# A change to a kernel

A Trainium2 kernel in raw Bass. Each change is traced through the code before it is run; then its result is given, and at the end why.

## The inputs

The reference program's inputs, by name, type and shape:

~~~text
x: float32 [12500, 256]
src: int32 [200000]
dst: int32 [200000]
edge_weight: float32 [200000]
L0_gnn_W: float32 [2, 4, 256, 32]
L0_gnn_b: float32 [2, 4, 32]
L0_gnn_att: float32 [1, 4, 64]
L0_gnn_scale: float32 [2, 4, 32]
L0_gnn_offset: float32 [2, 4, 32]
L1_gnn_W_msg: float32 [512, 256]
L1_gnn_b_msg: float32 [256]
L1_gnn_W_upd: float32 [512, 256]
L1_gnn_b_upd: float32 [256]
L1_gnn_gamma: float32 [256]
L1_gnn_beta: float32 [256]
~~~

## The kernel

This version passes the check below. Parts that the changes do not touch are left out, as marked.

~~~python
import concourse.bass as bass
from concourse import mybir
from contextlib import ExitStack
f32 = mybir.dt.float32
i32 = mybir.dt.int32
bf16 = mybir.dt.bfloat16
ALU = mybir.AluOpType
ACT = mybir.ActivationFunctionType
AX = mybir.AxisListType
N = 12500
E = 200000
NT = 98
# ... lines 13 to 20 left out
NC = 13
NB = 100
LANES = 125
COLS = 16
CAP = 48
PW = 5 * CAP + 2
LROWS = 19
LC = LROWS * 128
ZROW = NT * LROWS
C_ID, C_IO, C_LT, C_PID, C_STEP, C_DUMP = 0, 128, 256, 384, 385, 398
CW = 399
AW = 12032
A_M = 3
A_ROW = A_M + 2
A_BIAS = A_ROW + 3 + 2 + 15 + 1
A_CNT = A_BIAS + 4
A_FLAG = A_CNT + 2
# ... lines 38 to 45 stand in the diff
U_KEYS = {"u0": 4, "u1": 3}
U_EDGE = {"u0": 12, "u1": 12}
U_ROOT = 2 + 16
U_NORM = 7 + U_ROOT
U_X1 = 11 + U_ROOT + U_NORM
U_MID = U_X1 + 2
U_FIN = 5 + 2 * U_NORM
FIRSTS = [(2, c0, min(c0 + 4, NC)) for c0 in range(0, NC, 4)]
TABS = [(kind, c0, min(c0 + 4, NC)) for kind in range(2) for c0 in range(0, NC, 4)]
SHARED = {"b_" + n: ("s_" + m, NB) for n, m in (("hs", "oh"), ("me", "pr"), ("mm", "rk"), ("rc", "L"), ("rv", "F"), ("s2", "O"), ("sc", "lb"),
                                                ("sq", "ev"), ("var", "e2"), ("xc", "eq"), ("z", "or"), ("y", "pay"))}
SHARED.update({"d_xt" + g: ("a_xt" + g, 16 * (13 if g == "0" else 12)) for g in "012"})
# ... lines 58 to 96 left out
def sorting(e, body):
    for j in range(NB + 3):
        body(j, j % 4, j // 4, j < NP)
def uses(i, g, d, u):
    return i + ((g - d) // u + 1)
# ... lines 102 to 107 left out
def gnn(nc, x, xT, src, dst, srcB, dstB, ewB, dst0, W0, b0, att, scale, offset, Wm, bm, Wu, bu, gam, bet, cst, out):
    ctx = ExitStack()
    with ctx:
# ... lines 111 to 113 left out
        def S(name):
            name = SHARED[name][0] if name in SHARED else name
            if name not in sems:
                sems[name] = ctx.enter_context(nc.semaphore("q_" + name))
            return sems[name]
        def base(name):
            return SHARED[name][1] if name in SHARED else 0
        def waitn(e, name, v):
            if not isinstance(v, int) or v > 0:
                e.wait_ge(S(name), v + base(name))
        def dram(name, shape, dt=f32):
            return nc.dram_tensor(name, shape, dt).ap()
        srcT = dram("d_src", (CROWS, 128), i32)
        dstT = dram("d_dst", (CROWS, 128), i32)
        d_tile = dram("d_tile", (NC, 128), i32)
# ... lines 129 to 131 left out
        runs_l = d_l.rearrange("(a b c) -> a b c", b=CAP, c=2)
# ... lines 133 to 141 left out
        big = sb("big", [128, NT + 1, 256])
        tabE = sb("tabE", [128, NGT, 2, 4])
        tabD = sb("tabD", [128, NGT, 4], i32)
        tabN = sb("tabN", [128, NGT, 4])
        tabS = sb("tabS", [128, NGT, 4], i32)
# ... lines 147 to 150 left out
        trow = sb("trow", [NC, 128], i32)
        trowE = sb("trowE", [NC, 128], i32)
        zer = sb("zer", [128, 256])
        flg = sb("flg", [128, 1], i32)
# ... lines 155 to 171 left out
            def take(*shape):
                n = 1
                for s in shape:
                    n *= s
                v = buf[:, at[0]:at[0] + n]
                at[0] += n
                assert at[0] <= buf.shape[1], at[0]
                if len(shape) == 1:
                    return v
                names = "abcd"[:len(shape)]
                return v.rearrange(f"p ({' '.join(names)}) -> p {' '.join(names)}",
                                   **{k: s for k, s in zip(names, shape)})
            return take
        PS = [ctx.enter_context(nc.psum_tensor(f"ps{i}", [128, 512], f32)) for i in range(8)]
        s_const, s_w, s_pad, s_tab, s_dl = (S(n) for n in ("const", "w", "pad", "tab", "dl"))
        s_A = S("A")
        s_Ap, s_At, s_tl = (S(n) for n in ("Ap", "At", "tl"))
# ... lines 189 to 193 left out
        def q2(ap):
            return ap.rearrange("p (a b) -> p a b", a=2)
        def b16(v):
            return v.bitcast(bf16)
        def grid(v, n):
            return v.rearrange("p (a b) -> p a b", b=n)
        take = carve(big[:, :, :].rearrange("p a b -> p (a b)"))
        dst_i = take(1600).bitcast(i32)
        nxt_i = take(1600).bitcast(i32)
        row_i = take(1600).bitcast(i32)
        junk = take(1600)
        junk2 = take(1600)
        brow = take(3, 256)
        bpart = take(3, 256)
        brem = take(3, 256)
        bsum = take(3, 256)
        bbf = take(3, 128).bitcast(bf16)
        gS = take(NC, 128)
        gD = take(NC, 128)
        g13, h13 = (v[:, 0:NC * NT].rearrange("p (a b) -> p a b", a=NC) for v in (junk, junk2))
# ... lines 214 to 220 stand in the diff
        ngb = b16(take(64))
        ltb = b16(take(64))
        take = carve(flat)
        OHS = [b16(take((NT * COLS + 32) // 2)) for _ in range(4)]
        LB = [b16(take(NT // 2)) for _ in range(2)]
        PR = [grid(b16(take(NT * COLS // 2)), NT) for _ in range(2)]
        EQ = [grid(b16(take(120)), COLS - 1) for _ in range(2)]
        RK = grid(b16(take(COLS)), 2)
        OHR = grid(b16(take(CAP * COLS // 2)), CAP)
        PAY = [grid(b16(take(COLS * PW // 2)), PW) for _ in range(2)]
        EV = [take(5 * CAP + 1) for _ in range(2)]
        TK = [take(2 * CAP) for _ in range(2)]
        REC = [take(2 * CAP) for _ in range(4)]
        def ohs(v):
            return v[:, 0:NT * COLS].rearrange("p (c n) -> p c n", n=NT)
        def twos(v):
            return v.rearrange("p c (n t) -> p c n t", t=2)
        take = carve(A)
        padi = take(128).bitcast(i32)
        cnt = take(100)
        before = take(100)
        diag = take(100)
        thr, first, rows, part, lower, flag, wide = (take(1) for _ in range(7))
        ri = take(1).bitcast(i32)
        st, fi, la, nf, bA, bB, dC = (take(100) for _ in range(7))
        st_i, fi_i, la_i, le_i = (take(100).bitcast(i32) for _ in range(4))
        tS, cS, tfl = (take(NC) for _ in range(3))
# ... lines 248 to 261 stand in the diff
        UN = take(2, 128)
        srB = take(1600).bitcast(i32)
        dsB = take(1600).bitcast(i32)
        wB = take(1600)
        take = carve(A, top)
        gR = take(NC, 256)
        wi = take(NS).bitcast(i32)
        sli = take(NS).bitcast(i32)
        gE = take(NC * NT).rearrange("p (a b) -> p a b", a=NC)
        hE = take(NC * NT).rearrange("p (a b) -> p a b", a=NC)
        take = carve(A)
        OH = [take(4, 128) for _ in range(2)]
# ... lines 274 to 283 left out
        def FS(j):
            return q2(PS[1 + j % 2][:, 0:256])
# ... lines 286 to 290 left out
        take = carve(A)
# ... lines 292 to 294 left out
        take = carve(tabE[:, :, :, :].rearrange("p a b c -> p (a b c)"))
# ... lines 296 to 307 left out
        take = carve(big[:, :, :].rearrange("p a b -> p (a b)"))
        uS = take(1600).bitcast(i32)
        uD = take(1600).bitcast(i32)
        uW = take(1600)
        ukf, uct, ufl, udk, uwc = (take(1) for _ in range(5))
        uki, uk2, uix = (take(1).bitcast(i32) for _ in range(3))
# ... lines 314 to 319 left out
        v6 = take(4).bitcast(i32)
        def pair(t, j):
            return t[bass.ds(j * 256, 256), :].rearrange("(b p) c -> p b c", p=128)
# ... lines 323 to 326 left out
        def bc2(ap):
            return ap.unsqueeze(1).to_broadcast([128, 2, ap.shape[1]])
# ... lines 329 to 336 left out
        def done(j, last, lag=0):
            return isinstance(j, int) and not 0 <= j - lag < last
# ... lines 339 to 358 left out
        def _(e):
# ... lines 360 to 364 left out
            e.dma_start(srB[0:LANES, :], srcB).then_inc(S("s_in"), 16)
            e.dma_start(dsB[0:LANES, :], dstB).then_inc(S("s_in"), 16)
            e.dma_start(wB[0:LANES, :], ewB).then_inc(S("s_in"), 16)
# ... lines 368 to 372 left out
            for t, q in ((srcT, zer[:, 0:128].bitcast(i32)), (dstT, padi)):
                e.dma_start(t[1562:1563, 64:128], q[0:1, 0:64]).then_inc(s_tab, 16)
                e.dma_start(t[1563:1664, :], q[0:101, :]).then_inc(s_tab, 16)
            e.dma_start(rows_l[0:14 * 128, :].rearrange("(b p) c -> p b c", p=128),
                        zer[:, :].unsqueeze(1).to_broadcast([128, 14, 256])).then_inc(S("s_lz"), 16)
# ... lines 378 to 390 left out
            e.dma_start(scb[:, :], scale.rearrange("(a o) h d -> a (o h d)", a=1).to_broadcast([128, 256])).then_inc(s_w, 16)
# ... lines 392 to 394 left out
            def loadt(p, buf, j, g):
# ... lines 396 to 399 left out
                else:
                    e.dma_start(buf[g % 4], xT.rearrange("(k p) n -> p k n", p=128)[:, :, bass.ds(j * 256, 256)])\
# ... lines 402 to 410 left out
            def load(j, g, i):
# ... lines 412 to 414 left out
                if q >= 0:
                    waitn(e, "a_gm", q + 1)
                    e.dma_start(pair(d_t, q), TS[q % 4]).then_inc(S(f"a_ts{q % 4}"), 16)
# ... lines 418 to 489 left out
        def _(e):
# ... lines 491 to 494 left out
            e.indirect_dma_start(out=row_i[0:NT + 1, :], out_offset=None, in_=dst.rearrange("(p c) -> p c", p=125),
                                 in_offset=bass.IndirectOffsetOnAxis(ap=ri[0:NT + 1, :], axis=0)).then_inc(S("Ar"), 16)
            e.wait_ge(s_tab, 16 * 8)
            e.wait_ge(s_A, A_CHUNK)
            for k, (t, d) in enumerate(((dstF, gD.bitcast(i32)), (srcF, gS.bitcast(i32)))):
                for cc in range(NC):
                    e.indirect_dma_start(out=d[:, cc, :], out_offset=None, in_=t,
                                         in_offset=bass.IndirectOffsetOnAxis(ap=cI[:, cc:cc + 1], axis=1)).then_inc(S(f"Ag{k}"), 16)
            e.wait_ge(s_w, 16 * 13)
            e.wait_ge(S("s_prep"), S_PREP)
            e.wait_ge(S("s_lz"), 32)
            def sort(j, g, i, a):
                h = g % 2
                if not done(j, NB, 3):
                    q = 1 - h
# ... lines 510 to 525 stand in the diff
                                         in_=rec, in_offset=None).then_inc(S("s_sc"), 16)
            sorting(e, sort)
            e.wait_ge(S("s_sc"), 16 * NB)
            for g in range(4):
                e.wait_ge(S(f"a_ts{g}"), 16 * (13 if g == 0 else 12))
            e.wait_ge(S("tb"), T_CHUNK)
            for cc in range(NC):
                e.indirect_dma_start(out=gR[:, cc, :], out_offset=None, in_=rows_l,
                                     in_offset=bass.IndirectOffsetOnAxis(ap=cIe[:, cc:cc + 1], axis=0)).then_inc(S("tg"), 16)
            e.wait_ge(S("tb"), T_DONE)
            e.wait_ge(s_tl, 64)
            def gath0(j, g, i):
                waitn(e, "e_d", j - 3)
                for k in range(4):
                    e.indirect_dma_start(out=GB[g][:, k, :], out_offset=None, in_=d_t,
                                         in_offset=bass.IndirectOffsetOnAxis(ap=tabD[:, j, k:k + 1], axis=0)).then_inc(S(f"e_g{g}"), 16)
# ... lines 542 to 546 left out
            def gath(j, g, i):
                waitn(e, "f_ag", 2 * (j - 7))
                for k in range(4):
                    e.indirect_dma_start(out=G1[j % 8][:, k, :], out_offset=None, in_=d_p,
                                         in_offset=bass.IndirectOffsetOnAxis(ap=tabS[:, j, k:k + 1], axis=0)).then_inc(S(f"f_g{j % 8}"), 16)
            drive(e, NG, 4, gath)
            finished(e)
            def slow():
                e.dma_start(uS[0:LANES, :], srcB).then_inc(S("u_l"), 16)
                e.dma_start(uD[0:LANES, :], dstB).then_inc(S("u_l"), 16)
                e.dma_start(uW[0:LANES, :], ewB).then_inc(S("u_l"), 16)
                e.dma_start(wm[:, :, 0:256], Wm[0:256, :].rearrange("(k p) n -> p k n", p=128)).then_inc(S("u_l"), 16)
                e.dma_start(wm[:, :, 256:512], Wm[256:512, :].rearrange("(k p) n -> p k n", p=128)).then_inc(S("u_l"), 16)
                e.dma_start(scb[:, :], scale.rearrange("(a o) h d -> a (o h d)", a=1).to_broadcast([128, 256])).then_inc(S("u_l"), 16)
                def clear(j, g, i):
                    for a in (acc0, acc1):
                        e.dma_start(a[bass.ds(j * 128, 128), :], zer[:, :]).then_inc(S("u_z"), 16)
                looped(e, NT + 1, clear)
                e.wait_ge(S("u_z"), 32 * (NT + 1))
                def edges(name, tables, acc):
                    def one(j, g, i):
                        waitn(e, name + "v", j * U_EDGE[name] + U_KEYS[name])
                        go(e)
                        for t, k, o in tables:
                            e.indirect_dma_start(out=o[0:LANES, :], out_offset=None, in_=t,
                                                 in_offset=bass.IndirectOffsetOnAxis(ap=k[0:LANES, :], axis=0)).then_inc(S(name + "g"), 16)
                        waitn(e, name + "v", j * U_EDGE[name] + U_EDGE[name])
                        go(e)
                        e.indirect_dma_start(out=acc, out_offset=bass.IndirectOffsetOnAxis(ap=uix[0:LANES, :], axis=0),
                                             in_=uO[0:LANES, :], in_offset=None, compute_op=ALU.add).then_inc(S(name + "s"), 16)
# ... lines 577 to 579 left out
                def middle(j, g, i):
# ... lines 581 to 583 left out
                    e.dma_start(vA, acc0[bass.ds(j * 128, 128), :]).then_inc(S("u_m"), 16)
                    e.dma_start(vX, d_xp[bass.ds(j * 128, 128), :]).then_inc(S("u_m"), 16)
                    waitn(e, "umv", j * U_MID + U_X1)
                    go(e)
                    e.dma_start(d_x1[bass.ds(j * 128, 128), :], vN).then_inc(S("u_s"), 16)
                    waitn(e, "umv", j * U_MID + U_MID)
                    go(e)
                    e.dma_start(d_p[bass.ds(j * 128, 128), :], vPQ[:, 0:256]).then_inc(S("u_s"), 16)
                    e.dma_start(d_q[bass.ds(j * 128, 128), :], vPQ[:, 256:512]).then_inc(S("u_s"), 16)
# ... lines 593 to 597 left out
                def final(j, g, i):
# ... lines 599 to 601 left out
                    e.dma_start(vA, acc1[bass.ds(j * 128, 128), :]).then_inc(S("u_m"), 16)
                    e.dma_start(vX, d_x1[bass.ds(j * 128, 128), :]).then_inc(S("u_m"), 16)
# ... lines 604 to 607 left out
                    else:
                        e.dma_start(out[bass.ds(j * 128, 128), :], vN).then_inc(S("u_o"), 16)
# ... lines 610 to 613 left out
        def _(e):
            e.wait_ge(s_pad, 3)
            for n, (kind, c0, c1) in enumerate(TABS + FIRSTS):
                e.wait_ge(s_Ap, n + 3)
                v = PS[n % 2][:, 0:(c1 - c0) * 128].rearrange("p (a b) -> p a b", b=4)
                if kind == 0:
                    e.activation(tabN[:, c0 * 32:c1 * 32, :], v, ACT.Copy, scale=-1.0).then_inc(s_At, 1)
                elif kind == 1:
                    e.activation(tabS[:, c0 * 32:c1 * 32, :], v, ACT.Copy).then_inc(s_At, 1)
                else:
                    e.activation(tabK[:, c0 * 32:c1 * 32, :], v, ACT.Copy).then_inc(s_At, 1)
            def sort(j, g, i, a):
                h = g % 2
                if not done(j, NB):
                    waitn(e, "s_L", j + 1)
                    waitn(e, "s_pr", j - 1)
                    e.activation(LB[h][0:LANES, :], PS[h][0:LANES, 0:NT], ACT.Copy).then_inc(S("s_lb"), 1)
                    waitn(e, "s_F", j - 1)
# ... lines 632 to 646 stand in the diff
                    waitn(e, "a_lk", q + 1)
                    for b in range(2):
                        for d in range(4):
# ... lines 650 to 655 stand in the diff
            for t0 in range(0, NT + 1, 11):
                e.activation(big[:, t0:t0 + 11, :], zer[:, :].unsqueeze(1).to_broadcast([128, 11, 256]), ACT.Copy).then_inc(S("e_z"), 1)
            for n, (kind, c0, c1) in enumerate(TABS):
                e.wait_ge(S("tp"), n + 2)
                v = PS[n % 2][:, 0:(c1 - c0) * 128]
                if kind == 0:
                    e.activation(wi[:, c0 * 128:c1 * 128], v, ACT.Copy).then_inc(S("ta"), 1)
                else:
                    e.activation(tabE[:, c0 * 32:c1 * 32, 1, :], v.rearrange("p (a b) -> p a b", b=4), ACT.Copy).then_inc(S("ta"), 1)
            e.wait_ge(S("tb"), T_DONE)
            e.activation(iotaP, iota, ACT.Copy).then_inc(S("e_io"), 1)
            def edge0(j, g, i):
                if not done(j, NG, 1):
                    q = (g - 1) % 4
                    waitn(e, f"e_g{q}", 64 * uses(i, g, 1, 4))
                    for k in range(4):
                        a = e.activation(GB[q][:, k, :], GB[q][:, k, :], ACT.Copy, scale=tabE[:, j - 1, 1, k:k + 1])
                    a.then_inc(S("e_sw"), 1)
            def own(j, o):
                if o == 1:
                    waitn(e, "d_mm", j + 1)
                    e.activation(FS(j), FS(j), ACT.Relu).then_inc(S("d_re"), 1)
# ... lines 678 to 684 left out
            def node(p, o):
# ... lines 686 to 695 left out
                if o == 12:
# ... lines 697 to 699 left out
                    for b in range(2):
                        e.activation(XN[:, b, :], X1[p % 2][:, b, :], ACT.Identity,
                                     bias=sb2(p, 104 + b, 1), scale=sb2(p, 102 + b, 1)).then_inc(S("b_nm"), 1)
                if o == 14:
                    waitn(e, "b_mm", 3 * p)
                    waitn(e, "b_tr", p + 1)
                    e.activation(XT1, q4(PS[3][:, :]), ACT.Copy).then_inc(S("b_xt"), 1)
                if o == 16:
                    waitn(e, "b_s4", 16 * p)
                    waitn(e, "b_mm", 3 * p + 1)
                    e.activation(PB, q2(PS[3][:, :]), ACT.Copy).then_inc(S("b_pq"), 1)
                if o == 18:
                    waitn(e, "b_mm", 3 * p + 2)
                    e.activation(big[:, 2 * p + 1:2 * p + 3, :], q2(PS[3][:, :]), ACT.Copy).then_inc(S("b_pq"), 1)
                if o == 20:
                    waitn(e, "b_s3", 16 * (p + 1))
                    waitn(e, "b_mm", 3 * p + 3)
                    e.activation(PB, q2(PS[3][:, :]), ACT.Copy).then_inc(S("b_pq"), 1)
# ... lines 718 to 725 left out
            def onehot(j):
                waitn(e, "f_ag", 2 * (j - 3))
                for k in range(4):
                    s = e.activation(OH1[j % 4][:, k, :], iota, ACT.Square, bias=tabN[:, j, k:k + 1])
                s.then_inc(S("f_sq"), 1)
                waitn(e, "f_sq", j + 1)
                e.activation(OH1[j % 4], OH1[j % 4], ACT.Relu, scale=-1.0, bias=1.0).then_inc(S("f_oh"), 1)
            onehot(0)
            def node1(p, o):
                u = UH[p % 3]
                if o == 1:
                    waitn(e, "g_mm", p)
                    waitn(e, "g_tr", p + 1)
                    for b in range(2):
                        a = e.activation(AT[:, 2 * b:2 * b + 2, :], q4(PG[:, :])[:, 2 * b:2 * b + 2, :], ACT.Copy,
                                         scale=has[:, 2 * p + b:2 * p + b + 1])
                    a.then_inc(S("g_at"), 1)
                if o == 4:
                    waitn(e, "g_h", p + 1)
                    e.activation(u, u, ACT.Relu).then_inc(S("g_re"), 1)
# ... lines 746 to 748 left out
                if o == 9:
                    waitn(e, "g_a1", 2 * (p + 1))
                    waitn(e, "g_rn", p + 1)
                    for b in range(2):
                        e.activation(u[:, b, :], u[:, b, :], ACT.Identity,
                                     bias=sm(p, 104 + b, 1), scale=sm(p, 102 + b, 1)).then_inc(S("g_n1"), 1)
# ... lines 755 to 757 left out
                if o == 16:
                    waitn(e, "g_rm", p + 1)
                    for b in range(2):
                        e.activation(u[:, b, :], u[:, b, :], ACT.Identity,
                                     bias=sm(p, 54 + b, 1), scale=sm(p, 52 + b, 1)).then_inc(S("g_n2"), 1)
            for g in range(F_END):
                if g + 1 < NG:
                    onehot(g + 1)
                if g < NG:
                    waitn(e, "f_m", 2 * (g + 1))
                    e.activation(G1[g % 8], G1[g % 8], ACT.Relu).then_inc(S("f_re"), 1)
# ... lines 769 to 771 left out
        def _(e):
# ... lines 773 to 789 left out
            def bias(o, n):
# ... lines 791 to 795 left out
            e.wait_ge(S("s_prep"), S_PREP)
            e.wait_ge(s_At, len(TABS + FIRSTS))
            def sort(j, g, i, a):
                h = g % 2
                if not done(j, NB):
                    waitn(e, "s_lb", j - 1)
                    t = tfp[0:LANES, j * COLS:j * COLS + COLS, 0]
                    b15 = [LANES, COLS, COLS - 1]
                    o = grid(PS[h][:, 256:496], COLS - 1)
                    e.matmul(o, idb[0:LANES, :], t[:, 0:COLS - 1].unsqueeze(1).to_broadcast(b15), start=True, stop=False)
                    e.matmul(o, ngb[0:LANES, :], t.unsqueeze(2).to_broadcast(b15), start=False, stop=False)
                    e.matmul(o, idb[0:LANES, :], msk[0:LANES], start=False, stop=True)
                    waitn(e, "s_oh", j + 1)
                    for k in range(COLS):
                        m = e.matmul(PS[h][:, 0:NT], ltb[0:LANES, :], OHS[g][0:LANES, k * NT:(k + 1) * NT],
                                     start=(k == 0), stop=(k == COLS - 1))
                    m.then_inc(S("s_L"), 1)
                if not done(j, NB, 1):
                    q = 1 - h
# ... lines 815 to 826 stand in the diff
                    for b in range(2):
                        m = half(PS[6 + h][:, b * 128:(b + 1) * 128], XT0[g], b, 128, 0)
                    m.then_inc(S("a_mm"), 1)
                if not done(j, NB, 2):
                    waitn(e, "s_ev", j - 3)
                    waitn(e, "s_pay", j - 1)
                    for k in range(COLS):
                        m = e.matmul(PS[4 + h][:, 0:5 * CAP + 1], OHS[(g - 2) % 4][0:LANES, k * NT:k * NT + 128],
                                     PAY[h][0:LANES, k, 0:5 * CAP + 1],
                                     start=(k == 0), stop=(k == COLS - 1))
                    m.then_inc(S("s_O"), 1)
            sorting(e, sort)
            e.wait_ge(S("tb"), T_CNT)
            e.matmul(PS[6][:, 0:NT + 1], ones[0:NT, :], dg[0:NT, 0:NT + 1], start=True, stop=True).then_inc(S("tp"), 1)
            e.wait_ge(S("tg"), 16 * NC)
# ... lines 842 to 856 left out
            def node(p, o):
# ... lines 858 to 865 left out
                if o in (15, 17, 19):
# ... lines 867 to 869 left out
                    for b in range(2):
# ... lines 871 to 874 left out
                        if n != 1:
                            m = bias(v, 1 + n // 2)
                    m.then_inc(S("b_mm"), 1)
            def edge0(j, g, i):
                if not done(j, NG, 1):
# ... lines 880 to 938 left out
            def slow():
                def edges(name):
                    def one(j, g, i):
                        waitn(e, name + "v", j * U_EDGE[name] + 1)
                        e.transpose(PS[0][0:LANES, 0:LANES], ukf[0:LANES, :].to_broadcast([LANES, LANES]), ident[0:LANES, 0:LANES])\
                         .then_inc(S(name + "p"), 1)
                        waitn(e, name + "v", j * U_EDGE[name] + U_EDGE[name] - 1)
                        e.matmul(PS[1][0:LANES, 0:256], uE[0:LANES, 0:LANES], uM[0:LANES, :], start=True, stop=True)\
# ... lines 947 to 950 left out
                def middle(j, g, i):
# ... lines 952 to 958 left out
                    bias(PS[3][:, 0:256], 1).then_inc(S("ump"), 1)
# ... lines 960 to 962 left out
                def final(j, g, i):
# ... lines 964 to 972 left out
                    bias(PS[5][:, 0:256], 2).then_inc(S("ufp"), 1)
# ... lines 974 to 976 left out
        def _(e):
# ... lines 978 to 992 left out
            m = [0]
            def P1(ins):
                m[0] += 1
                ins.then_inc(S("s_prep"), 1)
                e.wait_ge(S("s_prep"), m[0])
            L = slice(0, LANES)
            P1(e.tensor_copy(ltb, ltri))
            P1(e.tensor_copy(idb, ident))
            P1(e.tensor_scalar(ngb, ident, -1.0, None, ALU.mult))
            P1(e.tensor_copy(iotaB, iota))
            b15 = [128, COLS, COLS - 1]
            P1(e.tensor_tensor(msk, iota[:, 0:COLS - 1].unsqueeze(1).to_broadcast(b15),
# ... lines 1005 to 1013 stand in the diff
            def doubled(v):
# ... lines 1015 to 1031 stand in the diff
            e.wait_ge(s_w, 16 * 13)
            A1(e.memset(onesb[:, :], 1.0))
            A1(e.memset(bsum[0:3], 0.0))
            for k in range(3):
                A1(e.tensor_copy(bbf[0:3], brow[0:3]))
                A1(e.tensor_copy(bpart[0:3], bbf[0:3]))
                A1(e.tensor_tensor(brow[0:3], brow[0:3], bpart[0:3], ALU.subtract))
                A1(e.tensor_scalar(brem[0:3], bpart[0:3], c[0:3, C_ID + k:C_ID + k + 1], None, ALU.mult))
                A1(e.tensor_tensor(bsum[0:3], bsum[0:3], brem[0:3], ALU.add))
            A1(e.tensor_copy(b3[:, :, :], bsum[0:3]))
            assert n[0] == A_BIAS
            e.wait_ge(S("Ar"), 16)
            A1(e.tensor_copy(junk2[0:NT + 1, :], row_i[0:NT + 1, :]))
            A1(e.tensor_scalar(junk[0:NT + 1, :], junk2[0:NT + 1, :], thr[0:NT + 1, :], 0.0, ALU.is_lt, ALU.add,
# ... lines 1046 to 1053 left out
            A1(e.tensor_tensor(dC[:, 0:NT], st[:, 1:NT + 1], st[:, 0:NT], ALU.subtract))
# ... lines 1055 to 1068 left out
            A1(e.tensor_tensor(dC[:, 1:NT], fi[:, 1:NT], fi[:, 0:NT - 1], ALU.subtract))
            b13 = [128, NC, NT - 1]
            A1(e.tensor_tensor(g13[:, :, 0:NT - 1], a[:, 1:NT].unsqueeze(1).to_broadcast(b13),
                               c[:, C_STEP:C_STEP + NC].unsqueeze(2).to_broadcast(b13), ALU.is_le))
            A1(e.tensor_tensor(h13[:, :, 0:NT - 1], g13[:, :, 0:NT - 1], dC[:, 1:NT].unsqueeze(1).to_broadcast(b13), ALU.mult))
            A1(e.tensor_reduce(tS, g13[:, :, 0:NT - 1], AX.X, ALU.add))
            A1(e.tensor_reduce(cS, h13[:, :, 0:NT - 1], AX.X, ALU.add))
            A1(e.tensor_copy(tI, tS))
            A1(e.scalar_tensor_tensor(tfl, c[:, C_STEP:C_STEP + NC], 128.0, cS, ALU.mult, ALU.add))
# ... lines 1078 to 1081 left out
            b98 = [128, NC, NT]
            A1(e.tensor_tensor(g13, a[:, 0:NT].unsqueeze(1).to_broadcast(b98),
                               c[:, C_STEP:C_STEP + NC].unsqueeze(2).to_broadcast(b98), ALU.is_equal))
            A1(e.tensor_reduce(nf[:, 0:NC], g13, AX.X, ALU.max))
            A1(e.tensor_scalar(nf[:, 0:NC], nf[:, 0:NC], -1.0, 1.0, ALU.mult, ALU.add))
# ... lines 1087 to 1089 left out
            A1(e.tensor_reduce(ovF, fsl[:, 0:NT], AX.X, ALU.max))
            A1(e.tensor_scalar(ovF, ovF, 0.0, None, ALU.is_gt))
            A1(e.tensor_scalar(tfl, tS, 128.0, None, ALU.mult))
            e.wait_ge(S("Ag0"), 16 * NC)
            A1(e.tensor_tensor(gD, gD.bitcast(i32), tfl.unsqueeze(2).to_broadcast([128, NC, 128]), ALU.subtract))
            assert n[0] == A_LOC
            e.wait_ge(S("Ag1"), 16 * NC)
            A1(e.tensor_copy(gS, gS.bitcast(i32)))
            for h in range(2):
                P1(e.memset(PAY[h][:, :, 5 * CAP:PW], 1.0))
            for g in range(4):
                P1(e.memset(OHS[g][:, NT * COLS:], 0.0))
# ... lines 1102 to 1146 stand in the diff
                    e.scalar_tensor_tensor(sm(q, 16, 8), sm(q, 0, 8), 0.2, sm(q, 0, 8), ALU.mult, ALU.max).then_inc(S("a_lk"), 1)
            sorting(e, sort)
            m = [0]
            def T1(ins):
                m[0] += 1
# ... lines 1152 to 1158 stand in the diff
            T1(e.tensor_copy(nrow[B], nri[B]))
            T1(e.tensor_tensor(ovA[B], run[B], lim[B], ALU.is_gt))
            T1(e.scalar_tensor_tensor(dg[B, NT:NT + 1], cm[B], float(CAP), ovA[B], ALU.is_gt, ALU.add))
            T1(e.tensor_scalar(dg[B, 0:NT], c[B, C_ID:C_ID + NT], nrow[B], None, ALU.mult))
            assert m[0] == T_CNT
            e.wait_ge(S("tp"), 1)
            T1(e.tensor_copy(nsr[:, 0:NT + 1], PS[6][:, 0:NT + 1]))
            T1(e.tensor_tensor(flg[:, :], nsr[:, NT:NT + 1], st[:, NT + 1:NT + 2], ALU.add))
            T1(e.tensor_copy(bA[:, 0:NT], nsr[:, 0:NT]))
            a, b = bA, bB
            for k in range(7):
                d = 1 << k
                T1(e.tensor_copy(b[:, 0:d], a[:, 0:d]))
                T1(e.tensor_tensor(b[:, d:NT], a[:, d:NT], a[:, 0:NT - d], ALU.add))
                a, b = b, a
            T1(e.tensor_scalar(dC[:, 0:NT], nsr[:, 0:NT], -1.0, float(LROWS), ALU.mult, ALU.add))
            T1(e.tensor_tensor(gE[:, :, 0:NT - 1], a[:, 0:NT - 1].unsqueeze(1).to_broadcast(b13),
                               c[:, C_STEP:C_STEP + NC].unsqueeze(2).to_broadcast(b13), ALU.is_le))
            T1(e.tensor_tensor(hE[:, :, 0:NT - 1], gE[:, :, 0:NT - 1], dC[:, 0:NT - 1].unsqueeze(1).to_broadcast(b13), ALU.mult))
            T1(e.tensor_reduce(tSe, gE[:, :, 0:NT - 1], AX.X, ALU.add))
            T1(e.tensor_copy(tIe, tSe))
            assert m[0] == T_TILE
            T1(e.tensor_reduce(cSe, hE[:, :, 0:NT - 1], AX.X, ALU.add))
            T1(e.tensor_tensor(tfe, cSe, c[:, C_STEP:C_STEP + NC], ALU.add))
            T1(e.tensor_scalar(cIe, tfe, 0.0, float(ZROW), ALU.max, ALU.min))
            assert m[0] == T_CHUNK
            T1(e.tensor_scalar(fsl[:, 0:NT], c[:, C_IO:C_IO + NT], -16.5, -27.5, ALU.mult, ALU.add))
            T1(e.tensor_tensor(fsl[:, 0:NT], fsl[:, 0:NT], a[:, 0:NT], ALU.add))
            T1(e.tensor_reduce(ovE, fsl[:, 0:NT], AX.X, ALU.max))
            T1(e.tensor_scalar(ovE, ovE, 0.0, None, ALU.is_gt))
            T1(e.tensor_tensor(flg[:, :], flg[:, :], ovE, ALU.add))
            T1(e.tensor_tensor(flg[:, :], flg[:, :], ovF, ALU.add))
            e.wait_ge(S("ta"), len(TABS))
            T1(e.tensor_scalar(sli, wi, 14, None, ALU.arith_shift_right))
            T1(e.tensor_scalar(tabE[:, :, 0, :], sli.rearrange("p (a b) -> p a b", b=4), -1.0, None, ALU.add))
            T1(e.tensor_scalar(wi, wi, 16383, None, ALU.bitwise_and))
            T1(e.tensor_scalar(tabD[:, :, :], wi.rearrange("p (a b) -> p a b", b=4), float(NROW - 1), None, ALU.min))
# ... lines 1196 to 1200 left out
            def edge0(j, g, i):
                p2 = not done(j, NG, 2)
# ... lines 1203 to 1206 left out
                if not done(j, NG):
                    e.tensor_tensor(OH[g % 2], iotaP.unsqueeze(1).to_broadcast(b4),
                                    tabE[:, j, 0, :].unsqueeze(2).to_broadcast(b4), ALU.is_equal).then_inc(S("e_oh"), 1)
# ... lines 1210 to 1215 left out
            def own(j, o):
                if o == 2:
# ... lines 1218 to 1220 left out
                    e.tensor_reduce(bh(so(j, 32, 8)), h4(FS(j)), AX.X, ALU.add).then_inc(S("d_hs"), 1)
                    waitn(e, "d_u", j + 1)
                    e.tensor_reduce(bh(so(j, 0, 8)), h4(US), AX.X, ALU.add).then_inc(S("d_ar"), 1)
# ... lines 1224 to 1228 left out
                if o == 4:
# ... lines 1230 to 1232 left out
                    e.tensor_tensor(h4(FS(j)), h4(FS(j)), bh(sm(j % 2, 40, 8)).unsqueeze(3).to_broadcast(hb), ALU.subtract)\
                     .then_inc(S("d_xc"), 1)
                if o == 6:
                    waitn(e, "d_s2", j + 1)
                    e.tensor_reduce(bh(so(j, 48, 8)), h4(SQ0), AX.X, ALU.add).then_inc(S("d_rv"), 1)
                    waitn(e, "d_rv", j + 1)
                    e.tensor_scalar(sm(j % 2, 56, 8), so(j, 48, 8), 1.0 / 32, 1e-9, ALU.mult, ALU.add).then_inc(S("d_var"), 1)
                if o == 8:
# ... lines 1241 to 1243 left out
                    e.tensor_tensor(h4(FS(j)), h4(FS(j)), bh(sm(j % 2, 72, 8)).unsqueeze(3).to_broadcast(hb), ALU.mult).then_inc(S("d_z"), 1)
# ... lines 1245 to 1254 left out
            def node(p, o):
                acc = big[:, 2 * p + 1:2 * p + 3, :]
                if o == 0:
# ... lines 1258 to 1260 left out
                    e.tensor_tensor(h4(YB), h4(acc[:, :, 0:128]), ats[:, 2 * p:2 * p + 2, :].unsqueeze(3).to_broadcast(hb), ALU.mult)\
# ... lines 1262 to 1265 left out
                if o == 1:
                    waitn(e, "b_v", p + 1)
                    e.tensor_reduce(bh(sb2(p, 32, 8)), h4(VV), AX.X, ALU.add).then_inc(S("b_hs"), 1)
                if o == 2:
# ... lines 1270 to 1273 left out
                    e.tensor_tensor(h4(XC1), h4(VV), bh(sb2(p, 40, 8)).unsqueeze(3).to_broadcast(hb), ALU.subtract).then_inc(S("b_xc"), 1)
                if o == 4:
                    waitn(e, "b_s2", p + 1)
                    e.tensor_reduce(bh(sb2(p, 48, 8)), h4(SQ1), AX.X, ALU.add).then_inc(S("b_rv"), 1)
                    waitn(e, "b_rv", p + 1)
                    e.tensor_scalar(sb2(p, 56, 8), sb2(p, 48, 8), 1.0 / 32, 1e-9, ALU.mult, ALU.add).then_inc(S("b_var"), 1)
                if o == 6:
# ... lines 1281 to 1284 left out
                    e.tensor_tensor(h4(Z1), h4(XC1), bh(sb2(p, 72, 8)).unsqueeze(3).to_broadcast(hb), ALU.mult).then_inc(S("b_z"), 1)
# ... lines 1286 to 1342 left out
            def message(j):
                if j < NG:
                    waitn(e, f"f_g{j % 8}", 64 * (j // 8 + 1))
                    for h in range(2):
                        waitn(e, "f_qe", 2 * j + h + 1)
                        v = G1[j % 8][:, 2 * h:2 * h + 2, :]
                        e.tensor_tensor(v, v, q2(turn(2 * j + h, QB)[:, :]), ALU.add).then_inc(S("f_m"), 1)
            def node1(p, o):
                u = UH[p % 3]
                if o == 3:
                    waitn(e, f"g_in{p % 3}", 16 * (p // 3 + 1))
                    waitn(e, "g_mm", p + 1)
                    e.tensor_tensor(u, u, q2(PG[:, :]), ALU.add).then_inc(S("g_h"), 1)
# ... lines 1356 to 1398 left out
            def slow():
# ... lines 1400 to 1408 left out
                def rsqrt(U, v, y, t):
                    U(e.tensor_scalar(t.bitcast(i32), v.bitcast(i32), 1, None, ALU.arith_shift_right))
                    U(e.tensor_scalar(y.bitcast(i32), t.bitcast(i32), -1.0, 1597463007.0, ALU.mult, ALU.add))
# ... lines 1412 to 1416 left out
                def norm(U, buf, to, n, eps):
# ... lines 1418 to 1421 left out
                    def wide(v):
                        return v[:, 0:n].unsqueeze(2).to_broadcast(b)
                    U(e.tensor_reduce(v1[:, 0:n], heads(buf), AX.X, ALU.add))
                    U(e.tensor_scalar(v1[:, 0:n], v1[:, 0:n], 1.0 / w, None, ALU.mult))
                    U(e.tensor_tensor(heads(vC), heads(buf), wide(v1), ALU.subtract))
                    U(e.tensor_tensor(vS, vC, vC, ALU.mult))
                    U(e.tensor_reduce(v2[:, 0:n], heads(vS), AX.X, ALU.add))
# ... lines 1429 to 1431 left out
                def edges(name, key, other):
                    def one(j, g, i):
# ... lines 1434 to 1436 left out
                        U(e.tensor_copy(ukf[L], key[L, bass.ds(j, 1)]))
                        U(e.tensor_copy(uki[L], key[L, bass.ds(j, 1)]))
                        U(e.tensor_copy(uk2[L], other[L, bass.ds(j, 1)]))
                        if name == "u0":
                            U(e.tensor_copy(uwc[L], uW[L, bass.ds(j, 1)]))
# ... lines 1442 to 1444 left out
                        U(e.tensor_tensor(uE[L, 0:LANES], PS[0][L, 0:LANES], ukf[L].to_broadcast([LANES, LANES]), ALU.is_equal))
                        U(e.tensor_tensor(uL[L, 0:LANES], uE[L, 0:LANES], c[L, C_LT:C_LT + LANES], ALU.mult))
                        U(e.tensor_reduce(uct[L], uL[L, 0:LANES], AX.X, ALU.add))
                        U(e.tensor_tensor(udk[L], c[L, C_DUMP:C_DUMP + 1], ukf[L], ALU.subtract))
                        U(e.scalar_tensor_tensor(ufl[L], uct[L], 0.5, udk[L], ALU.is_gt, ALU.mult))
                        U(e.tensor_tensor(uix[L], ufl[L], ukf[L], ALU.add))
                        waitn(e, name + "g", (16 if name == "u0" else 32) * (j + 1))
                        go(e)
                        if name == "u0":
                            U(e.tensor_scalar(uM[L], uG[L], uwc[L], None, ALU.mult))
                        else:
                            U(e.tensor_tensor(uM[L], uG[L], uQ[L], ALU.add))
                            U(e.tensor_scalar(uM[L], uM[L], 0.0, None, ALU.max))
                        waitn(e, name + "p", 2 * j + 2)
                        go(e)
                        U(e.tensor_copy(uO[L], PS[1][L, 0:256]))
# ... lines 1461 to 1463 left out
                def middle(j, g, i):
# ... lines 1465 to 1470 left out
                    U(e.tensor_tensor(h1(vY), h1(vA[:, 0:128]),
                                      ats[:, bass.ds(j, 1), :].rearrange("p a h -> p (a h)").unsqueeze(2).to_broadcast(hd), ALU.mult))
# ... lines 1473 to 1546 left out
~~~

## The check

Each version is built for the chip and then run in the instruction-level simulator with its race detector on. The run must end, and the outputs must be finite and agree with the reference within bounds. A version can fail by a data race, a semaphore race, a deadlock, NaN or inf, wrong values, a read of memory that it has not written, or a refusal by the build. The simulator fills memory that was never written with NaN and refuses most reads of bytes that still belong to an earlier tile.

## Change 1, to the kernel above

~~~diff
--- before.py
+++ after.py
@@ -38,8 +38,8 @@
 A_TILE = A_FLAG + 8 + 14 + 2 + 4 + 1
 A_CHUNK = A_TILE + 4
 A_LOC = A_CHUNK + 10
-S_PREP = 10 + 13 + 6
-T_CNT = 7
+S_PREP = 9 + 13 + 6
+T_CNT = 9
 T_TILE = T_CNT + 3 + 14 + 5
 T_CHUNK = T_TILE + 3
 T_DONE = T_CHUNK + 10
@@ -214,7 +214,7 @@
         flat = big[:, :, :].rearrange("p a b -> p (a b)")
         take = carve(flat, 8000 + 3456 + 2 * NC * 128)
         tfp = grid(b16(take(1600)), 2)
-        payp = b16(take(8000)).rearrange("p (a c t) -> p a c t", a=5, t=2)
+        payp = b16(take(8000)).rearrange("p (c a t) -> p c a t", a=5, t=2)
         iotaB = b16(take(64))
         msk = grid(b16(take(120)), COLS - 1)
         idb = b16(take(64))
@@ -248,14 +248,16 @@
         cI, tI = (take(NC).bitcast(i32) for _ in range(2))
         dbi = take(100).bitcast(i32)
         dbase = take(100)
-        run, lim, tl, cm, ncnt, nrow, ovA, ovE, ovF = (take(1) for _ in range(9))
+        lim, tl, cm, ncnt, nrow, ovA, ovE, ovF, over = (take(1) for _ in range(9))
         offi = [take(1).bitcast(i32) for _ in range(4)]
         nci = take(1).bitcast(i32)
         nri = take(1).bitcast(i32)
         dg, nsr, fsl = (take(100) for _ in range(3))
         tSe, cSe, tfe = (take(NC) for _ in range(3))
         cIe, tIe = (take(NC).bitcast(i32) for _ in range(2))
-        top = 128 + 100 * 19 + 8 + 9 + 6 + NC * 10
+        ends = take(NB + 1)
+        made = take(NB)
+        top = 128 + 100 * 19 + 8 + 9 + 6 + NC * 10 + 2 * NB + 1
         take = carve(A, top)
         XT0 = [take(2, 256) for _ in range(4)]
         TS = [take(2, 256) for _ in range(4)]
@@ -510,16 +512,12 @@
                     ev, tk, rec = EV[q][0:NT], TK[q][0:NT], REC[(g - 3) % 4][0:NT]
                     waitn(e, "s_ev", j - 2)
                     e.tensor_tensor(tk, ev[:, 0:2 * CAP], ev[:, 2 * CAP:4 * CAP], ALU.add).then_inc(S("s_k0"), 1)
-                    e.tensor_scalar(offi[(g - 3) % 4][0:NT, :], run[0:NT, :], lim[0:NT, :], None, ALU.min).then_inc(S("s_k1"), 1)
-                    e.tensor_scalar(cm[0:NT, :], cm[0:NT, :], ev[:, 5 * CAP:5 * CAP + 1], None, ALU.max).then_inc(S("s_k1"), 1)
-                    waitn(e, "s_k1", (j - 3) * 3 + 1)
-                    e.tensor_tensor(run[0:NT, :], run[0:NT, :], ev[:, 5 * CAP:5 * CAP + 1], ALU.add).then_inc(S("s_k1"), 1)
                     waitn(e, "s_k0", j - 2)
                     both = rec.rearrange("p (r k) -> p r k", k=2)
                     e.tensor_tensor(both[:, :, 1], tk[:, CAP:2 * CAP], ev[:, 4 * CAP:5 * CAP], ALU.add).then_inc(S("s_k2"), 1)
                     e.tensor_tensor(both[:, :, 0], tk[:, 0:CAP], dbase[0:NT, bass.ds(j - 3, 1)].to_broadcast([NT, CAP]), ALU.add)\
                      .then_inc(S("s_k2"), 1)
-                    waitn(e, "s_k1", (j - 2) * 3)
+                    waitn(e, "s_of", j - 2)
                     waitn(e, "s_k2", (j - 2) * 2)
                     waitn(e, "s_sc", (j - 3) * 16)
                     e.indirect_dma_start(out=runs_l, out_offset=bass.IndirectOffsetOnAxis(ap=offi[(g - 3) % 4][0:NT, :], axis=1),
@@ -632,15 +630,6 @@
                     e.activation(EQ[h][0:LANES], grid(PS[h][0:LANES, 256:496], COLS - 1), ACT.Square).then_inc(S("s_e2"), 1)
                     waitn(e, "s_e2", j + 1)
                     e.activation(EQ[h][0:LANES], EQ[h][0:LANES], ACT.Relu, scale=-1.0, bias=1.0).then_inc(S("s_eq"), 1)
-                if a:
-                    waitn(e, f"a_ts{g}", 16 * uses(i, g, 4, 4))
-                    waitn(e, "a_mm", j + 1)
-                    e.activation(TS[g % 4][:, :, 0:128], q2(PS[6 + h][:, 0:256]), ACT.Relu).then_inc(S("a_re"), 1)
-                if not done(j, NB, 2):
-                    waitn(e, "s_k1", (j - 3) * 3)
-                    waitn(e, "s_k2", (j - 3) * 2)
-                    waitn(e, "s_O", j - 1)
-                    e.activation(EV[h][0:NT, :], PS[4 + h][0:NT, 0:5 * CAP + 1], ACT.Copy).then_inc(S("s_ev"), 1)
                 q = j - 2
                 if 0 <= q < NP:
                     waitn(e, "a_re", q + 1)
@@ -650,6 +639,24 @@
                             v = e.activation(TS[q % 4][:, b, 128 + 32 * d:160 + 32 * d], TS[q % 4][:, b, 32 * d:32 * d + 32], ACT.Copy,
                                              scale=sm(q, 16 + 4 * b + d, 1))
                     v.then_inc(S("a_gm"), 1)
+                if a:
+                    waitn(e, f"a_ts{g}", 16 * uses(i, g, 4, 4))
+                    waitn(e, "a_mm", j + 1)
+                    e.activation(TS[g % 4][:, :, 0:128], q2(PS[6 + h][:, 0:256]), ACT.Relu).then_inc(S("a_re"), 1)
+                if not done(j, NB, 2):
+                    waitn(e, "s_run", q)
+                    waitn(e, "s_of", q)
+                    e.activation(over[0:NT, :], ends[0:NT, q:q + 1], ACT.Relu, scale=-1.0, bias=lim[0:NT, :]).then_inc(S("s_ov"), 1)
+                    waitn(e, "s_k0", q - 1)
+                    waitn(e, "s_k2", (q - 1) * 2)
+                    waitn(e, "s_O", q + 1)
+                    e.activation(EV[h][0:NT, :], PS[4 + h][0:NT, 0:5 * CAP + 1], ACT.Copy).then_inc(S("s_ev"), 1)
+                    waitn(e, "s_ov", q + 1)
+                    waitn(e, "s_sc", 16 * (q - 3))
+                    e.activation(offi[q % 4][0:NT, :], over[0:NT, :], ACT.Identity, scale=-1.0, bias=lim[0:NT, :]).then_inc(S("s_of"), 1)
+                    waitn(e, "s_ev", q + 1)
+                    e.activation(ends[0:NT, q + 1:q + 2], EV[h][0:NT, 5 * CAP:5 * CAP + 1], ACT.Identity,
+                                 bias=ends[0:NT, q:q + 1]).then_inc(S("s_run"), 1)
             sorting(e, sort)
             e.wait_ge(S("s_sc"), 16 * NB)
             e.wait_ge(S("lc"), 16)
@@ -815,12 +822,13 @@
                     waitn(e, "s_rk", j - 2)
                     waitn(e, "s_eq", j)
                     waitn(e, "s_pr", j)
-                    o = PS[2 + q][:, 0:15 * COLS]
-                    e.matmul(o, idb[0:LANES, :], EQ[q][0:LANES], start=True, stop=False)
-                    for k in range(6):
-                        e.matmul(o, idb[0:LANES, :], PR[q][0:LANES, :, 15 * k:15 * k + 15], start=False, stop=False)
-                    e.matmul(grid(o, 15)[:, :, 0:NT - 90], idb[0:LANES, :], PR[q][0:LANES, :, 90:NT], start=False, stop=True)\
-                     .then_inc(S("s_F"), 1)
+                    o = grid(PS[2 + q][:, 0:7 * COLS], 7)
+                    e.matmul(o, idb[0:LANES, :], EQ[q][0:LANES, :, 0:7], start=True, stop=False)
+                    e.matmul(o, idb[0:LANES, :], EQ[q][0:LANES, :, 7:14], start=False, stop=False)
+                    e.matmul(o[:, :, 0:1], idb[0:LANES, :], EQ[q][0:LANES, :, 14:15], start=False, stop=False)
+                    for k in range(NT // 7):
+                        m = e.matmul(o, idb[0:LANES, :], PR[q][0:LANES, :, 7 * k:7 * k + 7], start=False, stop=(k == NT // 7 - 1))
+                    m.then_inc(S("s_F"), 1)
                 if a:
                     waitn(e, "a_re", j - 1)
                     waitn(e, f"a_xt{g}", 16 * uses(i, g, 0, 4))
@@ -1005,9 +1013,8 @@
                                iota[:, 0:COLS].unsqueeze(2).to_broadcast(b15), ALU.is_ge))
             P1(e.tensor_scalar(msk, msk, 1000.0, None, ALU.mult))
             P1(e.tensor_scalar(tl, c[:, C_PID:C_PID + 1], float(LC), None, ALU.mult))
-            P1(e.tensor_copy(run, tl))
+            P1(e.tensor_copy(ends[:, 0:1], tl))
             P1(e.tensor_scalar(lim, tl, float(LC - CAP), None, ALU.add))
-            P1(e.memset(cm, 0.0))
             e.wait_ge(S("s_in"), 64)
             P1(e.tensor_scalar(junk[L].bitcast(i32), srB[L], 7, None, ALU.arith_shift_right))
             b2t = [LANES, NB * COLS, 2]
@@ -1015,17 +1022,17 @@
                 return v.unsqueeze(2).to_broadcast(b2t)
             P1(e.tensor_copy(tfp[L], doubled(junk[L].bitcast(i32))))
             P1(e.tensor_scalar(junk[L].bitcast(i32), srB[L], 127, None, ALU.bitwise_and))
-            P1(e.tensor_scalar(payp[L, 0], doubled(junk[L].bitcast(i32)), 1.0, 16384.0, ALU.add, ALU.mult))
+            P1(e.tensor_scalar(payp[L, :, 0], doubled(junk[L].bitcast(i32)), 1.0, 16384.0, ALU.add, ALU.mult))
             P1(e.tensor_copy(dbase, dbi))
             b100 = [LANES, NB, COLS]
             P1(e.tensor_tensor(grid(junk2[L], COLS), grid(dsB[L], COLS), dbase[L].unsqueeze(2).to_broadcast(b100), ALU.subtract))
-            P1(e.tensor_copy(payp[L, 2], doubled(junk2[L])))
+            P1(e.tensor_copy(payp[L, :, 2], doubled(junk2[L])))
             P1(e.tensor_scalar(junk[L], junk2[L], 255.0, 0.0, ALU.is_gt, ALU.add, accum_out=wide[L]))
-            P1(e.tensor_copy(payp[L, 1], doubled(wB[L])))
-            P1(e.tensor_tensor(junk[L], wB[L], payp[L, 1, :, 0], ALU.subtract))
-            P1(e.tensor_copy(payp[L, 3], doubled(junk[L])))
-            P1(e.tensor_tensor(junk2[L], junk[L], payp[L, 3, :, 0], ALU.subtract))
-            P1(e.tensor_copy(payp[L, 4], doubled(junk2[L])))
+            P1(e.tensor_copy(payp[L, :, 1], doubled(wB[L])))
+            P1(e.tensor_tensor(junk[L], wB[L], payp[L, :, 1, 0], ALU.subtract))
+            P1(e.tensor_copy(payp[L, :, 3], doubled(junk[L])))
+            P1(e.tensor_tensor(junk2[L], junk[L], payp[L, :, 3, 0], ALU.subtract))
+            P1(e.tensor_copy(payp[L, :, 4], doubled(junk2[L])))
             A1(e.tensor_tensor(junk[0:125, :], dst_i[0:125, :], nxt_i[0:125, :], ALU.is_gt))
             A1(e.tensor_reduce(flag[0:125, :], junk[0:125, :], AX.X, ALU.add))
             A1(e.tensor_tensor(flag[0:125, :], flag[0:125, :], wide[0:125, :], ALU.add))
@@ -1102,45 +1109,46 @@
             assert m[0] == S_PREP
             def sort(j, g, i, a):
                 h = g % 2
+                q = j - 1
+                f = TS[q % 4][:, :, 0:128]
+                if not done(j, NB, 2):
+                    waitn(e, "s_or", j - 2)
+                    waitn(e, "s_F", j - 1)
+                    with nc.allow_low_precision("counts below 256"):
+                        e.tensor_reduce(RK[L], grid(PS[2 + h][L, 0:7 * COLS], 7).unsqueeze(2).to_broadcast([LANES, COLS, 2, 7]),
+                                        AX.X, ALU.add)\
+                         .then_inc(S("s_rk"), 1)
                 if not done(j, NB):
                     waitn(e, "s_O", j - 3)
                     b49 = [LANES, COLS, NT // 2, 2]
                     e.tensor_tensor(twos(ohs(OHS[g][L])), iotaB[L, 0:NT].rearrange("p (n t) -> p n t", t=2).unsqueeze(1).to_broadcast(b49),
                                     tfp[L, bass.ds(j * COLS, COLS), :].unsqueeze(2).to_broadcast(b49), ALU.is_equal).then_inc(S("s_oh"), 1)
-                if not done(j, NB, 1):
-                    waitn(e, "s_F", j - 2)
-                    waitn(e, "s_lb", j)
-                    e.tensor_tensor(PR[1 - h][L], ohs(OHS[(g - 1) % 4][L]),
-                                    LB[1 - h][L, :].unsqueeze(1).to_broadcast([LANES, COLS, NT]), ALU.mult).then_inc(S("s_pr"), 1)
-                q = j - 1
                 if 0 <= q < NP:
-                    f = TS[q % 4][:, :, 0:128]
                     waitn(e, "a_ar", q)
                     waitn(e, "a_re", q + 1)
                     e.tensor_tensor(UN, f, bc2(attb[:, 128:256]), ALU.mult).then_inc(S("a_u"), 1)
                 if not done(j, NB, 2):
-                    waitn(e, "s_or", j - 2)
-                    waitn(e, "s_F", j - 1)
-                    with nc.allow_low_precision("counts below 256"):
-                        e.tensor_reduce(RK[L], grid(PS[2 + h][L, 0:15 * COLS], 15).unsqueeze(2).to_broadcast([LANES, COLS, 2, 15]),
-                                        AX.X, ALU.add)\
-                         .then_inc(S("s_rk"), 1)
                     waitn(e, "s_pay", j - 2)
                     waitn(e, "s_rk", j - 1)
                     b24 = [LANES, COLS, CAP // 2, 2]
                     e.tensor_tensor(twos(OHR[L]), iotaB[L, 0:CAP].rearrange("p (n t) -> p n t", t=2).unsqueeze(1).to_broadcast(b24),
                                     RK[L].unsqueeze(2).to_broadcast(b24), ALU.is_equal)\
                      .then_inc(S("s_or"), 1)
+                if not done(j, NB, 1):
+                    waitn(e, "s_F", j - 2)
+                    waitn(e, "s_lb", j)
+                    e.tensor_tensor(PR[1 - h][L], ohs(OHS[(g - 1) % 4][L]),
+                                    LB[1 - h][L, :].unsqueeze(1).to_broadcast([LANES, COLS, NT]), ALU.mult).then_inc(S("s_pr"), 1)
                 if 0 <= q < NP:
                     waitn(e, "a_u", q + 1)
                     e.tensor_reduce(bh(sm(q, 0, 8)), h4(UN), AX.X, ALU.add).then_inc(S("a_ar"), 1)
                 if not done(j, NB, 2):
                     waitn(e, "s_O", j - 3)
                     waitn(e, "s_or", j - 1)
-                    for k in range(5):
-                        p = e.tensor_tensor(twos(PAY[h][L, :, k * CAP:(k + 1) * CAP]), twos(OHR[L]),
-                                            payp[L, k, bass.ds((j - 2) * COLS, COLS), :].unsqueeze(2).to_broadcast(b24), ALU.mult)
-                    p.then_inc(S("s_pay"), 1)
+                    b5 = [LANES, COLS, 5, CAP // 2, 2]
+                    e.tensor_tensor(PAY[h][L, :, 0:5 * CAP].rearrange("p c (a n t) -> p c a n t", a=5, t=2),
+                                    twos(OHR[L]).unsqueeze(2).to_broadcast(b5),
+                                    payp[L, bass.ds((j - 2) * COLS, COLS)].unsqueeze(3).to_broadcast(b5), ALU.mult).then_inc(S("s_pay"), 1)
                 if 0 <= q < NP:
                     waitn(e, "a_gm", q - 3)
                     waitn(e, "a_ar", q + 1)
@@ -1152,7 +1160,10 @@
                 ins.then_inc(S("tb"), 1)
                 e.wait_ge(S("tb"), m[0])
             B = slice(0, NT)
-            e.wait_ge(S("s_k1"), 3 * NB)
+            e.wait_ge(S("s_run"), NB)
+            run = ends[:, NB:NB + 1]
+            T1(e.tensor_tensor(made[B], ends[B, 1:NB + 1], ends[B, 0:NB], ALU.subtract))
+            T1(e.tensor_reduce(cm[B], made[B], AX.X, ALU.max))
             T1(e.tensor_tensor(ncnt[B], run[B], tl[B], ALU.subtract))
             T1(e.tensor_scalar(nci[B], ncnt[B], 127.0, None, ALU.add))
             T1(e.tensor_scalar(nri[B], nci[B], 7, None, ALU.arith_shift_right))
~~~

### Trace

1. Hunks in order.
 - Constants: S_PREP 29→28, T_CNT 7→9.
 - payp order changes from a,c,t to c,a,t.
 - Carve of A: run leaves; over, ends (101) and made (100) enter; top grows by 201.
 - Pool sort: the three s_k1 ops leave, and a wait on s_of enters.
 - ScalarE sort: the TS gating block moves ahead of the TS Relu. The EV copy gains over, offi and ends, with s_ov, s_of and s_run.
 - TensorE: the F sum in PS[2+q] becomes 16x7 instead of 16x15.
 - VectorE prep: ends[:,0] is seeded, the cm memset leaves, and payp writes are re-indexed.
 - VectorE sort: RK moves first, PR moves after OHR, and five PAY products become one.
 - Tail: made and cm are computed from ends.

2. Counts. In prep, the copy to run becomes a copy to ends and one memset leaves, so 29-1=28. TensorE, Pool and VectorE use the same constant. In the tail the T1 calls before `assert m[0] == T_CNT` are made, cm, ncnt, nci, nri, nrow, ovA, dg column, dg: 9. Both agree.

3. Space in A. top = 128+1900+8+9+6+130+201 = 2382. The singles are still nine in that line (run out, over in). First overlay: XT0 2048 + TS 2048 + UN 256 + 4800 = 9152, ending at 11534. Second: gR 3328, gE and hE 1274 each, wi and sli NS each; with NS = 13*128 (table width c1*128 up to 13) that is 3328, ending at 11586. AW is 12032. ends and made lie below top, so neither overlay covers them.

4. payp. 8000 words hold 16000 bf16 = 1600*5*2. `payp[L, :, 0]` is [125,1600,2], matching `doubled(...)`; `payp[L, :, 1, 0]` is [125,1600]. All five planes 0..4 are still written before s_prep 28.

5. Is the single PAY product legal? Its shape is [125,16,5,24,2]. Output: c step 242, then (a n t) is one run of 240. OHR: c step 48, a step 0, (n t) a run of 48. payp: c step 10 and a step 2 with count 5 join into 80 of step 2, then step 0 x24, then 1x2. So each operand reduces to at most three free dims, which is the `s3s3d3_tt` form that the Trainium skill's page on DVE scalar operands mentions. The old a,c,t order would not have joined. Whether the builder joins dims is not printed; the patterns themselves fit. Start partitions are all 0. Elements pair up: column a*48+n of record c gets onehot(n)*payp[c,a].

6. F sum. NT=98=14*7, so k=0..13 covers columns 0..97. EQ columns 0:7, 7:14 and 14:15 cover all 15; the last adds into `o[:, :, 0:1]`. The first matmul starts over all 112 columns and sets their bits, so later narrow writes accumulate. The reduce reads exactly 7*COLS. The sum equals the old one. Stop is only on k=13, where the increment of s_F sits.

7. Does moving RK first race? At VectorE j it reads PS[2+h] for record j-2 after s_F j-1. TensorE at j writes parity 1-h for j-1 after s_rk j-2, which covers the read of j-3. RK is rewritten after s_or j-2. OHR is rewritten after s_pay j-2, PAY[h] after s_O j-3 (record j-4). OHS[g] at j replaces j-4: s_O j-3 covers its matmul reader, and s_F j-1 implies s_pr j-1, which covers the PR reader. PR reads OHS of j-1; s_lb j implies s_L j and so s_oh j. All ordered.

8. ends chain on ScalarE, which needs semaphores on its own results. j=2, q=0: waits on 0 vanish; over reads ends[0] and lim. Those come from prep; ScalarE has passed `s_L`, posted by TensorE after s_prep 28. Then EV, s_ov 1, offi[0], s_ev 1, ends[1] = EV[240] + ends[0], s_run 1. q=1 waits s_run 1 and s_of 1 before reusing over and reading ends[1]. Last q=99 writes ends[100], inside 101 columns. The tail waits s_run 100.

9. EV reuse. q=50 overwrites EV of 48. Readers of 48: Pool tk (s_k0 49 waited), Pool `both[:, :, 1]` (s_k2 98 waited), ScalarE's own ends op (s_run 49, covered by s_run 50). The old s_k1 wait has replacements for every reader left. TensorE rewrites PS[4+h] after s_ev j-3, as the copy of j-4 needs.

10. offi. Value is lim - relu(lim - ends) = min(lim, ends); magnitudes stay near 98*2432 = 238336, exact in fp32, then int32. Slot q%4: Pool at j=q+3 uses (g-3)%4 = q%4 and waits s_of q+1. Rewriting for q needs scatter q-4 finished: s_sc 16*(q-3). Can that be met by partial counts? Pool waits (j-3)*16 before each scatter, so only one is in flight and the multiple is unambiguous. TK reuse is covered by Pool's own earlier s_k2 wait.

11. Cycle search at j=50. ScalarE's gating (q=48) needs a_lk 49, from VectorE trip 49. That trip needs s_F 48, s_lb 49, a_re 49 and a_gm 45: ScalarE trips up to 48. TensorE's F on trip 50 is behind s_pr 50. VectorE trip 50 reaches PR after s_F 49 and s_lb 50, both from trip 49. TensorE's F there needs s_eq 50, also from trip 49. s_oh 51 needs s_F 49, from TensorE trip 49, already issued. The EV part needs s_O 49, needing s_pay 49 from VectorE trip 50; that needs nothing of ScalarE trip 50. Pool's s_k2 98 comes on trip 51 for count 49*2? Correction: the wait is (48-1)*2 = 94, which Pool posts on trip 49 (q=46). It needs only s_ev 47. s_sc 16*45 is scatter 44, Pool trip 47, needing s_of 45. No cycle. a_ts for tile 46 needs a_gm 47, now issued even earlier.

12. First and last trips. At j=0, `TS[q % 4]` with q=-1 is only a view. Tail trips j=100..102: ScalarE does q=98, 99 at j=100, 101, and Pool issues 97..99. VectorE's PR at j=100 uses record 99.

13. Tail values. made = differences of ends = per-record counts, cm their max, same as the old running max from 0. run = ends[:,100] is tl plus all counts. Rows read are 0:98, all written: column 0 by the prep, the rest by ScalarE. Semaphores grow by two names net; the total is not printed.

14. Weighing: nothing printed fails. The riskiest new access is ScalarE's write of `offi[q % 4]`, closed by `waitn(e, "s_sc", 16 * (q - 3))` with serial scatters. Remaining doubt lies in how the build takes the five-dim PAY operands and in the semaphore total. A pass is the forecast.

Verdict before the run: it passes the check (chance of passing: 80 in 100).

### Result

The version failed with a data race.

~~~text
RaceCondition: Single-core race (core 0)
WRITE(big) without proper synchronization with prior op READ(big) which is Activation instruction #1153, but this WRITE is only synchronized with Activation instructions through #1152.
Prior Instruction I-16687 : ACT Activation wait:S[q_s_ev]>=100 out=[dt.float32@arena_set+2281:[[12032, 98], [1, 1]]] in=[dt.float32@big_set+9859:[[25344, 98], [1, 1]], dt.float32@arena_set+2280:[[12032, 98], [1, 1]], 1, 0] func=ActivationFunctionType.Identity  update:S[q_s_run]++1
Current Instruction I-16693 : ACT Activation out=[dt.float32@big_set+8448:[[25344, 128], [1, 2816]]] in=[dt.float32@zer_set:[[256, 128], [0, 11], [1, 256]], 0, 1, 0] func=ActivationFunctionType.Copy  update:S[q_e_z]++1
~~~

## Trying a fix

ScalarE's zeroing of `big` may start before its own last read of `EV[1]` has ended. The prior instruction waits for s_ev 100 and writes arena offset 2281 from 2280, so it is the q=99 write of `ends[0:NT, q + 1:q + 2]`, reading `big` at 9859. The write at 8448 is the copy for t0=33 (33*256); its 2816 columns cover 9859. Between them stand only waits on `s_sc` and `lc`. Scatter 99 waits for s_of 100 and s_k2 200, so `s_sc` covers the `offi` write, #1152, but not #1153, which posts s_run 100. The change moved the count's reader from Pool, where `s_k1` preceded the scatter, to ScalarE. A repair must wait for s_run 100 before the zeroing; doing so after the loop leaves each scatter free. VectorE's tail already waits for it.

~~~diff
--- before.py
+++ after.py
@@ -660,4 +660,5 @@
             sorting(e, sort)
             e.wait_ge(S("s_sc"), 16 * NB)
+            e.wait_ge(S("s_run"), NB)
             e.wait_ge(S("lc"), 16)
             for t0 in range(0, NT + 1, 11):
~~~

The wait for s_run 100 puts the last `ends` write, and with it the read of `EV[1]`, before every zeroing copy. The semaphore gets exactly one increment for each of the 100 records, all issued earlier on ScalarE, so the wait can be met and adds no cycle. No buffer or count changes. The last `over`, `offi` and `EV` writes are already ordered by s_ov, s_of and s_ev. What remains is a later fault in the tail that this race hid. Chance of passing: 90 in 100.

The patched version passed the check.

The passing run confirms that ordering the last `ends` activation before the zeroing was enough; the patched version was not run on a chip. The patch cures the fault and keeps the change whole. A Pool wait for `s_run` 100 before the last scatter could have served too, through `s_sc` (not run), so the try's "must wait" was too strict: the order is needed, not this one wait. The try's "only waits" was also wrong: the copies for t0 of 0, 11 and 22 stand between the two instructions as well.

## Why change 1 failed

The deciding rule comes from the message: program order between two ScalarE activations does not count as synchronization, so a wait or an explicit drain must cover the earlier instruction, directly or through another engine's wait. In the kernel before the change only Pool read `EV`, and its reads were ordered before the scatters that `s_sc` counts.

Harm on a chip is unlikely (not run). The Trainium skill's PSUM page calls ScalarE's queue strict FIFO, and its ScalarE page puts back-to-back overlap near 93 ns. Three activations of 2816 elements separate this one-column read from the write. If the chip keeps that order by itself, the added wait changes no result there and only gives the check the order that it asks for.

The trace in hindsight. No step visited the code just behind `sorting(e, sort)` on ScalarE, `for t0 in range(0, NT + 1, 11):`, which overwrites the whole of big. Step 9 closed EV reuse only between records: for q=50 it listed the ends activation as a reader covered by `waitn(e, "s_run", q)`. That wait covers earlier records and never q=99, the last.

Step 12 stopped at the loop's final trips. Step 8 noted that the tail waits for s_run 100, but that wait stands on VectorE. Whether the old exit wait still covered every EV reader was not checked.

The printed code showed that it did not: the last `s_of` implies only `s_run` 99, and ScalarE posts `s_run` after `s_of`. Step 14's "nothing printed fails" was therefore false. The counts in step 2 and the two more semaphore names in step 13 hold on recount.

To carry over. When a change gives a loop buffer a new reader, follow that reader's last trip past the loop to the next overwrite under any name, and check that a wait or an explicit drain there covers the reader, directly or through another engine's wait, even on the same engine.
